# A change to a kernel

A Trainium2 kernel in raw Bass. Each change is traced through the code before it is run; then its result is given, and at the end why.

## The inputs

From the reference program:

~~~python
kernel_name = 'mk_macaron_d2_jaxref_r8_e0b0c8'
~~~

The reference program's inputs, by name, type and shape:

~~~text
L0_attn_x: float32 [4, 512, 128]
L0_attn_wq: float32 [128, 128]
L0_attn_wk: float32 [128, 128]
L0_attn_wv: float32 [128, 128]
L0_attn_out_w: float32 [128, 128]
L0_attn_out_b: float32 [128]
L0_ffn_q_node_w: float32 [15, 128]
L0_ffn_q_node_b: float32 [15]
L0_ffn_q_w1: float32 [16, 128, 64]
L0_ffn_q_b1: float32 [16, 64]
L0_ffn_q_w2: float32 [16, 64, 128]
L0_ffn_q_b2: float32 [16, 128]
L0_ffn_k_node_w: float32 [15, 128]
L0_ffn_k_node_b: float32 [15]
L0_ffn_k_w1: float32 [16, 128, 64]
L0_ffn_k_b1: float32 [16, 64]
L0_ffn_k_w2: float32 [16, 64, 128]
L0_ffn_k_b2: float32 [16, 128]
L0_ffn_v_node_w: float32 [15, 128]
L0_ffn_v_node_b: float32 [15]
L0_ffn_v_w1: float32 [16, 128, 64]
L0_ffn_v_b1: float32 [16, 64]
L0_ffn_v_w2: float32 [16, 64, 128]
L0_ffn_v_b2: float32 [16, 128]
L1_attn_norm_w: float32 [128]
L1_attn_W_in: float32 [128, 512]
L1_attn_conv_w: float32 [256, 4]
L1_attn_conv_b: float32 [256]
L1_attn_W_x: float32 [256, 96]
L1_attn_W_dt: float32 [64, 256]
L1_attn_b_dt: float32 [256]
L1_attn_A_log: float32 [256, 16]
L1_attn_D: float32 [256]
L1_attn_W_out: float32 [256, 128]
L1_ffn_gate_w: float32 [8, 128]
L1_ffn_gate_bias: float32 [8]
L1_ffn_w1: float32 [8, 256, 128]
L1_ffn_w2: float32 [8, 128, 256]
L1_ffn_w3: float32 [8, 256, 128]
L1_ffn_sw1: float32 [256, 128]
L1_ffn_sw2: float32 [128, 256]
L1_ffn_sw3: float32 [256, 128]
~~~

## The kernel

This version passes the check below. Parts that the changes do not touch are left out, as marked.

~~~python
from contextlib import ExitStack
import numpy as np
import concourse.bass as bass
from concourse import mybir
F32 = mybir.dt.float32
F32R = mybir.dt.float32r
BF16 = mybir.dt.bfloat16
ALU = mybir.AluOpType
ACT = mybir.ActivationFunctionType
AX_X = mybir.AxisListType.X
P = 128
T = 512
NT = T // P
BATCHES = 4
PAIRS = BATCHES // 2
LEAVES, LEAF_W, TREES = 16, 64, 3
M1 = LEAVES * LEAF_W // P
STEPS = TREES * M1
EXPERTS, MLPS = 8, 9
MSTEPS = MLPS * 2
HEADS, DH, SLOTS = 16, 8, 6
NSTATE, NHALF = 16, 2
EPS = 1e-5
LEAF_SCALE = float(np.float32(1.0) / np.sqrt(P).astype(np.float32))
HEAD_SCALE = float(1.0 / np.sqrt(np.float32(DH)))
LAYERS = ["ffn", "mha", "ffn", "moe", "mamba", "moe"]
UNITS = [(kind, batch) for kind in LAYERS for batch in range(2)]
COUNT = {kind: sum(1 for u in UNITS if u[0] == kind) for kind in LAYERS}
COUNT["unit"], COUNT["pair"] = len(UNITS), 1
PART_RUNS = [(0, 3, 0), (3, 2, 1), (5, 1, 2)]
QUADS = HEADS // 4
SLOTS_4 = [(0, 0, 4)] + [(qt, h, n) for qt, n in ((1, 2), (2, 1), (3, 1)) for h in range(0, 4, n)]
NS1 = len(SLOTS_4)
STEPS_4 = 2 * NT
NS2 = QUADS * STEPS_4
def heads_plan():
    early, rate = NS1 + 1 + 8, 1.6
    jobs = []
    for quad in range(QUADS):
        jobs += [("slot", quad * NS1 + n) for n in range(NS1)] + [("turn", quad)]
    plan = {-1: jobs[:early]}
    for step in range(NS2):
        at = [int(early + rate * (step + n)) for n in range(2)]
        plan[step] = jobs[at[0]:at[1]]
        if step % STEPS_4 == 5 and step > STEPS_4:
            plan[step].append(("rows", step // STEPS_4 - 1))
    plan[NS2] = [("rows", QUADS - 1)]
    return plan
HEADS_PLAN = heads_plan()
HEADS_JOBS = [job for step in sorted(HEADS_PLAN) for job in HEADS_PLAN[step]]
DVE_STAGES = {0: "stats", 2: "rows", 4: "rms", 6: "low", 8: "first", 10: "second", 12: "third", 13: "scores",
              14: "fourth", 15: "combine", 16: "k first", 17: "row", 18: "k second", 20: "k rest", 22: "k last"}
POOL_STAGES = {0: "guess", 3: "rms", 8: "exp 0", 9: "exp 1", 10: "exp 2", 11: "exp 3"}
ACT_STAGES = {5: "high", 8: "exp 0", 11: "q 0", 13: "q 1", 15: "q 2", 19: "k 0", 21: "k 1", 23: "k 2"}
PE_STAGES = {4: "turn", 7: "first", 9: "second", 11: "third", 13: "fourth", 15: "k first", 16: "weights",
             17: "k second"}
EXPS = [f"exp {t}" for t in range(NT)]
HEAD_PARTS = [f"{side} {c}" for side in "qk" for c in range(3)]
HEAD_ROTATIONS = ["first", "second", "k first", "k second"]
HEAD_RESIDUALS = ["third", "fourth", "k rest", "k last"]
HEAD_LAG = 8
def stage_at(table, i, kind):
    late = ("turn", "high", "low")
    if kind == "mamba":
        table = {n + 2 * (name in late): name for n, name in table.items() if name in late + ("stats", "rows", "rms", "guess")}
    return table.get(i)
MAX_ROW = SLOTS * DH
class Signal:
    def __init__(self, sem, kind, per, step=1):
        self.sem, self.kind, self.per, self.step = sem, kind, per, step
        self.made = 0
    def by(self, instruction):
        self.made += 1
        instruction.then_inc(self.sem, self.step)
    def at(self, k, i):
        assert 0 <= i < self.per and 0 <= k < COUNT[self.kind]
        return (k * self.per + i + 1) * self.step
    def whole(self):
        assert self.made == self.per * COUNT[self.kind], (self.made, self.per, self.kind)
def program(nc, A, out):
    with ExitStack() as ctx:
        def sb(name, shape, dt=F32, stack=ctx):
            return stack.enter_context(nc.sbuf_tensor(name, shape, dt))
        def sem(name):
            return ctx.enter_context(nc.semaphore(name))
        bank = ctx.enter_context(nc.psum_tensor("bank", [P, 8, T], F32))
        fw1 = [sb(f"fw1_{s}", [P, TREES, M1 * P], F32R) for s in "hl"]
        fw2 = [sb(f"fw2_{s}", [P, TREES, M1, P], F32R) for s in "hl"]
        mw = [sb(f"mw_{s}", [P, MLPS, 6, P], F32R) for s in "hl"]
        aw = [sb(f"aw_{s}", [P, 5, P], F32R) for s in "hl"]
        win = [sb(f"win_{s}", [P, 4, P], F32R) for s in "hl"]
        rw = [sb(f"rw_{s}", [P, 96 + EXPERTS], F32R) for s in "hl"]
        biasw = sb("biasw", [P, TREES * (M1 * P + P)], BF16)
        b1w = biasw[:, 0:TREES * M1 * P].rearrange("p (t n) -> p t n", t=TREES)
        b2w = biasw[:, TREES * M1 * P:].rearrange("p (t n) -> p t n", t=TREES)
        owT = sb("owT", [P, P])
        out_b = sb("out_b", [P, P])
        half = sb("half", [P, NT, EXPERTS])
        euler = sb("euler", [P, NT, EXPERTS])
        wx = sb("wx", [P, NHALF, 160])
        wdt = sb("wdt", [64, NHALF, P])
        wout = sb("wout", [P, NHALF, P])
        col = sb("col", [P, 20])
        leaf_thr, node_b, norm_w = (col[:, i:i + 1] for i in range(3))
        conv_w = col[:, 5:13].rearrange("p (m c) -> p m c", m=NHALF)
        conv_b, b_dt, d_skip = col[:, 13:15], col[:, 15:17], col[:, 17:19]
        amat = sb("amat", [P, NHALF, NSTATE])
        gate_b = sb("gate_b", [P, EXPERTS])
        tri = sb("tri", [P, EXPERTS, EXPERTS])
        ident = sb("ident", [P, P])
        cbf = sb("cbf", [P, 3, P], BF16)
        identb, mask_qk, mask_kq = cbf[:, 0, :], cbf[:, 1, :], cbf[:, 2, :]
        tree = sb("tree", [96, TREES, P], BF16)
        pick = sb("pick", [96, 32], BF16)
        X = sb("X", [P, 2, NT, P])
        xn = sb("xn", [P, 2, NT, P])
        xT = [sb(f"xT_{s}", [P, 2, T], F32R) for s in "hl"]
        R = sb("R", [P, 2, TREES, T], BF16)
        xm = [R[:, p, 0:2, :].rearrange("p a t -> p (a t)").bitcast(F32).rearrange("p (t d) -> p t d", t=NT)
              for p in range(2)]
        cmp = [R[:, p, 1:3, :].rearrange("p a t -> p (a t)").bitcast(F32)
               .rearrange("p (c t a b) -> p c t a b", c=2, t=NT, a=EXPERTS) for p in range(2)]
        dbit = sb("dbit", [96, T], BF16)
        st = sb("st", [P, NT, 6])
        mv = sb("mv", [P, NT, 2])
        small = sb("small", [P, 8, NT])
        lnv, y0, ve, y2, rstd, gmax, gsum, grec = (small[:, i, :] for i in range(8))
        gbuf = sb("gbuf", [P, 8, NT, EXPERTS])
        glog, gexp, gsc, gbi, grank, gcmb, gr1, gr2 = (gbuf[:, i] for i in range(8))
        cparts = sb("cparts", [P, NT, 96], BF16)
        s = ExitStack()
        stage_fw1 = sb("stage_fw1", [P, TREES, M1 * P], F32, s)
        stage_fw2 = sb("stage_fw2", [P, TREES, M1, P], F32, s)
        stage_b = sb("stage_b", [P, TREES * (M1 * P + P)], F32, s)
        rest_b = sb("rest_b", [P, TREES * (M1 * P + P)], F32, s)
        stage_m8 = sb("stage_m8", [P, 6 * P], F32, s)
        s.close()
        stage_ma, stage_mb = stage_fw1[:].rearrange("p t n -> p (t n)"), stage_fw2[:].rearrange("p t m d -> p (t m d)")
        spare = R[:].rearrange("p a b t -> p (a b t)").bitcast(F32)
        stage_aw, stage_win, stage_rw = spare[:, 0:640], spare[:, 640:1152], spare[:, 1152:1152 + 96 + EXPERTS]
        mwf = [mw[c][:].rearrange("p e n d -> p (e n d)") for c in range(2)]
        HALF_MW = EXPERTS * 3 * P
        splits = [("fw1_in", [fw1[c][:].rearrange("p t n -> p (t n)") for c in range(2)],
                   stage_fw1[:].rearrange("p t n -> p (t n)")),
                  ("fw2_in", [fw2[c][:].rearrange("p t m d -> p (t m d)") for c in range(2)],
                   stage_fw2[:].rearrange("p t m d -> p (t m d)")),
                  ("small_in", [aw[c][:].rearrange("p n d -> p (n d)") for c in range(2)], stage_aw),
                  ("small_in", [win[c][:].rearrange("p n d -> p (n d)") for c in range(2)], stage_win),
                  ("small_in", [rw[c][:] for c in range(2)], stage_rw),
                  ("small_in", [mwf[c][:, 2 * HALF_MW:] for c in range(2)], stage_m8[:]),
                  ("mwa_in", [mwf[c][:, 0:HALF_MW] for c in range(2)], stage_ma),
                  ("mwb_in", [mwf[c][:, HALF_MW:2 * HALF_MW] for c in range(2)], stage_mb)]
        s = ExitStack()
        f_h = [sb(f"f_h{c}", [P, 4, T], F32R, s) for c in "hl"]
        f_q = [sb(f"f_q{c}", [P, T], F32R, s) for c in "hl"]
        f_k = [sb(f"f_k{c}", [P, T], F32R, s) for c in "hl"]
        f_vT = sb("f_vT", [P, T], F32, s)
        f_v = sb("f_v", [P, NT, P], F32, s)
        f_p = sb("f_p", [P, 2, T], F32, s)
        f_pT = sb("f_pT", [P, NT, T], F32, s)
        f_s = sb("f_s", [P, 5, NT], F32, s)
        s.close()
        s = ExitStack()
        m_sl = sb("m_sl", [P, 2, T], F32, s)
        m_t = sb("m_t", [P, 2, T], F32, s)
        m_h = sb("m_h", [P, 3, T], F32, s)
        m_hh = [sb(f"m_hh{c}", [P, 3, T], F32R, s) for c in "hl"]
        m_yT = sb("m_yT", [P, T], F32, s)
        s.close()
        s = ExitStack()
        a_q = sb("a_q", [P, HEADS // 2, T], BF16, s)
        a_k = sb("a_k", [P, HEADS, T], BF16, s)
        a_v = sb("a_v", [P, NT, HEADS, 32], F32, s)
        a_p = sb("a_p", [P, 4, 2, T], F32, s)
        rope = sb("rope", [P, 2, T], F32, s)
        a_o = sb("a_o", [P, T], F32, s)
        a_mx = sb("a_mx", [P, QUADS, NT, 4], F32, s)
        a_mr = sb("a_mr", [P, NT, 4], F32, s)
        a_mp = sb("a_mp", [P, QUADS, NT, 3, 4], BF16, s)
        a_rec = sb("a_rec", [P, NT, 4], F32, s)
        s.close()
        a_parts = R[:, 0]
        a_rows = R[:, 1, 0:2].rearrange("p a t -> p (a t)").bitcast(F32).rearrange("p (t f) -> p t f", t=NT)
        a_mT = R[0:12, 1, 2]
        def a_rot(p):
            return [xn[:, b].rearrange("p t d -> p (t d)") for b in (p, 1 - p)]
        s = ExitStack()
        n_xp = sb("n_xp", [P, NHALF, T + 4], F32, s)
        n_xc = sb("n_xc", [P, NHALF, T], F32, s)
        n_sz = sb("n_sz", [P, NHALF, T], F32, s)
        n_dtr = sb("n_dtr", [64, T], F32, s)
        n_dt = sb("n_dt", [P, NHALF, T], F32, s)
        n_dtx = sb("n_dtx", [P, NHALF, T], F32, s)
        n_da = sb("n_da", [P, NHALF, T], F32, s)
        n_db = sb("n_db", [P, NHALF, T], F32, s)
# ... lines 196 to 203 left out
        stack_dram = nc.dram_tensor("stack_dram", [2, 2, P // 2, HEADS // 2, T], BF16, kind="Internal").ap()
        max_dram = nc.dram_tensor("max_dram", [QUADS, 12, T], BF16, kind="Internal").ap()
        signals = []
        def sig(name, kind, per, step=1):
            signals.append(Signal(sem(name), kind, per, step))
            return signals[-1]
# ... lines 210 to 216 left out
        bias_dve = sem("bias_dve")
        amat_done = sem("amat_done")
        unit_done = sem("unit_done")
        x_in = sem("x_in")
        x_out = sem("x_out")
        dve_step = sem("dve_step")
        g_var = sig("g_var", "unit", 1)
        g_rsq = sig("g_rsq", "unit", 1)
        r_var = sig("r_var", "mamba", 1)
        r_rsq = sig("r_rsq", "mamba", 1)
        g_xn = sig("g_xn", "unit", 1)
        g_tr = sig("g_tr", "unit", 1)
        g_xh = sig("g_xh", "unit", 1)
        g_xl = sig("g_xl", "unit", 1)
        t_sc = sig("t_sc", "ffn", 1)
        t_bit = sig("t_bit", "ffn", 1)
        t_cnt = sig("t_cnt", "ffn", TREES)
        t_sel = sig("t_sel", "ffn", TREES)
        e_log = sig("e_log", "moe", 1)
        e_sub = sig("e_sub", "moe", 1)
        e_exp = sig("e_exp", "moe", NT)
        e_prt = sig("e_prt", "moe", 1)
        e_tr = sig("e_tr", "moe", 1)
        e_row = sig("e_row", "moe", 1)
        f_s1 = sig("f_s1", "ffn", STEPS)
        f_hi = sig("f_hi", "ffn", STEPS)
        f_lo = sig("f_lo", "ffn", STEPS)
        f_s2 = sig("f_s2", "ffn", STEPS)
        f_evh = sig("f_evh", "ffn", TREES)
        f_evl = sig("f_evl", "ffn", 2)
        f_vtr = sig("f_vtr", "ffn", 1)
        f_vok = sig("f_vok", "ffn", 1)
        f_sco = sig("f_sco", "ffn", NT)
        f_max = sig("f_max", "ffn", NT)
        f_prob = sig("f_prob", "ffn", NT)
        f_ptr = sig("f_ptr", "ffn", NT)
        f_pok = sig("f_pok", "ffn", NT)
        f_pv = sig("f_pv", "ffn", NT)
        m_a = sig("m_a", "moe", MSTEPS)
        m_b = sig("m_b", "moe", MSTEPS)
        m_cr = sig("m_cr", "moe", EXPERTS)
        m_silu = sig("m_silu", "moe", MSTEPS)
        m_ts = sig("m_ts", "moe", 2 * EXPERTS)
        m_hs = sig("m_hs", "moe", MSTEPS)
        m_hi = sig("m_hi", "moe", MSTEPS)
        m_lo = sig("m_lo", "moe", MSTEPS)
        m_s2 = sig("m_s2", "moe", MSTEPS)
        m_y = sig("m_y", "moe", 1)
        m_ytr = sig("m_ytr", "moe", 1)
        a_proj = sig("a_proj", "mha", 4)
        a_took = sig("a_took", "mha", 4)
        a_vpr = sig("a_vpr", "mha", 1)
        a_rotd = sig("a_rotd", "mha", 2)
        a_prt = sig("a_prt", "mha", 6)
        a_res = sig("a_res", "mha", 4)
        a_fill = sig("a_fill", "mha", 3)
        a_vok = sig("a_vok", "mha", 1)
        a_wr = sig("a_wr", "mha", 12, 16)
        a_ldq = [sig(f"a_ldq_{n}", "mha", 1, 16) for n in range(2)]
        a_ldk = [sig(f"a_ldk_{n}", "mha", 2, 16) for n in range(2)]
        a_rld = sig("a_rld", "pair", 1, 16)
        a_s1 = sig("a_s1", "mha", QUADS * NS1)
        a_m1 = sig("a_m1", "mha", QUADS * NS1)
        a_mpt = sig("a_mpt", "mha", QUADS)
        a_mtr = sig("a_mtr", "mha", QUADS)
        a_mok = sig("a_mok", "mha", QUADS)
        a_mwr = sig("a_mwr", "mha", QUADS, 16)
        a_mld = sig("a_mld", "mha", 2 * QUADS, 16)
        a_s2 = sig("a_s2", "mha", NS2)
        a_e2 = sig("a_e2", "mha", NS2)
        a_pv = sig("a_pv", "mha", 4 * NT)
        a_osb = sig("a_osb", "mha", 4)
        a_otr = sig("a_otr", "mha", 4)
        a_norm = sig("a_norm", "mha", 4)
        a_ctr = sig("a_ctr", "mha", 1)
        a_cok = sig("a_cok", "mha", 1)
        a_out = sig("a_out", "mha", 1)
        n_in = sig("n_in", "mamba", 4)
        n_fill = sig("n_fill", "mamba", 1)
        n_xps = sig("n_xps", "mamba", 2)
        n_cvs = sig("n_cvs", "mamba", 2)
        n_sil = sig("n_sil", "mamba", 4)
        n_xdb = sig("n_xdb", "mamba", 2)
        n_dtc = sig("n_dtc", "mamba", 1)
        n_bc1 = sig("n_bc1", "mamba", 1)
        n_bcp = sig("n_bcp", "mamba", 1)
        n_dtp = sig("n_dtp", "mamba", 2)
        n_abss = sig("n_abss", "mamba", 2)
        n_us = sig("n_us", "mamba", 1)
        n_lns = sig("n_lns", "mamba", 1)
        n_a1 = sig("n_a1", "mamba", 1)
        n_lows = sig("n_lows", "mamba", 1)
        n_poss = sig("n_poss", "mamba", 1)
        n_dts = sig("n_dts", "mamba", 1)
        n_dtxs = sig("n_dtxs", "mamba", 1)
        n_br = sig("n_br", "mamba", NSTATE)
        n_cr = sig("n_cr", "mamba", NSTATE)
        n_das = sig("n_das", "mamba", 2 * NSTATE)
        n_csc = sig("n_csc", "mamba", NSTATE)
        n_dbs = sig("n_dbs", "mamba", 2 * NSTATE)
        n_scan = sig("n_scan", "mamba", 2 * NSTATE)
        n_hcs = sig("n_hcs", "mamba", 2 * NSTATE)
        n_ya = sig("n_ya", "mamba", 2 * NSTATE)
        n_y = sig("n_y", "mamba", 1)
        n_o = sig("n_o", "mamba", 1)
        kth = [sum(1 for v in UNITS[:u] if v[0] == UNITS[u][0]) for u in range(len(UNITS))]
        NU = len(UNITS)
        def unit_end(eng, j, u):
            eng.drain().then_inc(unit_done, 1)
            if u < NU - 1:
                eng.wait_ge(unit_done, 4 * (u + 1))
            else:
                eng.wait_ge(pair_done, j + 1)
        def job_bank(i):
            return (4, 5, 2, 3)[i % 4] if i < len(HEADS_PLAN[-1]) - 8 else 4 + i % 2
        def flat(ap):
            return ap.rearrange("p a b -> p (a b)")
        numbers = [x.num for x in (unit_done, x_in, x_out, dve_step)] + [x.sem.num for x in signals]
        assert numbers == list(range(unit_done.num, unit_done.num + len(numbers)))
        block = ctx.enter_context(nc.Block())
        NSMALL = 17
        @block.sync
        def _(sp):
            def load(dst, name, signal, part=slice(None)):
                sp.dma_start(dst, A[name][:, part] if name == "mw" else A[name]).then_inc(arrived[signal], 16)
            load(splits[0][2], "fw1", "fw1_in")
            load(stage_b[:], "bias", "bias_in")
            load(splits[1][2], "fw2", "fw2_in")
            small = [(stage_aw, "aw"), (stage_win, "win"), (stage_rw, "rw")] + \
                    [(t[:], name) for t, name in ((owT, "owT"), (wx, "wx"), (wdt, "wdt"), (wout, "wout"), (col, "col"),
                                                  (amat, "a_log"), (gate_b, "gate_b"), (tri, "tri"), (ident, "ident"),
                                                  (out_b, "out_b"), (cbf, "cbf"), (tree, "tree"), (pick, "pick"))]
            assert len(small) + 1 == NSMALL
            for dst, name in small:
                load(dst, name, "small_in")
            load(stage_m8[:], "mw", "small_in", slice(2 * HALF_MW, None))
            sp.wait_ge(low_done, 1)
            load(stage_ma, "mw", "mwa_in", slice(0, HALF_MW))
            sp.wait_ge(low_done, 2)
            load(stage_mb, "mw", "mwb_in", slice(HALF_MW, 2 * HALF_MW))
            for side, name in enumerate(("q_rows", "k_rows")):
                for odd in range(2):
                    sp.dma_start(stack_dram[side, odd, MAX_ROW:], A[name][:, odd]).then_inc(rows_in, 16)
            sp.wait_ge(rows_in, 64)
            with sp.Fori(0, PAIRS) as j:
                for p in range(2):
                    sp.dma_start(X[:, p], A["x"][bass.ds(j * 2 + p, 1)].rearrange("o t p d -> p (o t) d")) \
                        .then_inc(x_in, 16)
                for u, (kind, p) in enumerate(UNITS):
                    k = kth[u]
                    if kind == "mha":
                        sp.wait_ge(unit_done, 4 * u)
                        sp.wait_ge(a_wr.sem, a_wr.at(k, 11))
                        for n in range(2):
                            pairs = slice(4 * n, 4 * n + 4)
                            a_ldq[n].by(sp.dma_start(a_q[:, pairs], stack_dram[0].rearrange("o r h t -> (o r) h t")[:, pairs]))
                        for quad in range(QUADS):
                            sp.wait_ge(a_mok.sem, a_mok.at(k, quad))
                            a_mwr.by(sp.dma_start(max_dram[quad], a_mT))
                            sp.wait_ge(a_mwr.sem, a_mwr.at(k, quad))
                            for odd in range(2):
                                r = 64 * odd + MAX_ROW
                                a_mld.by(sp.dma_start(a_q[r:r + 3, 2 * quad:2 * quad + 2],
                                                      max_dram[quad].rearrange("(c h o) t -> o c h t", c=3, o=2)[odd]))
                    if u + 1 < NU and UNITS[u + 1][0] == "mha":
                        k = kth[u + 1]
                        if k == 0:
                            sp.wait_ge(unit_done, 4 * u)
                            a_rld.by(sp.dma_start(rope[:], A["rope"]))
                        for side in range(2):
                            sp.wait_ge(a_prt.sem, a_prt.at(k, 3 * side + 2))
                            for slot, n, part in PART_RUNS:
                                for odd in range(2):
                                    src = a_parts[64 * odd:64 * odd + 64]
                                    src = src[:, part:part + 1].to_broadcast([64, n, T]) if side == 0 else src[:, 0:n]
                                    dst = stack_dram[side, odd, DH * slot:DH * (slot + n)]
                                    a_wr.by(sp.dma_start(dst.rearrange("(c d) h t -> (d h) c t", c=n), src))
                sp.wait_ge(unit_done, 4 * NU)
                for p in range(2):
                    sp.dma_start(out[bass.ds(j * 2 + p, 1)].rearrange("o t p d -> p (o t) d"), X[:, p]).then_inc(x_out, 16)
                sp.wait_ge(x_out, 32)
                sp.sem_clear(range(numbers[0], numbers[-1] + 1))
                sp.sem_inc(pair_done, 1)
        @block.gpsimd
        def _(pool):
            pool.memset(half[:], -0.5)
            pool.memset(euler[:], float(np.exp(np.float32(1.0))))
            pool.memset(cparts[:], 0.0).then_inc(setup_done, 1)
            pool.wait_ge(setup_done, 3)
            def prologue(u, stage):
                if u == NU:
                    return
                kind, p = UNITS[u]
                k = kth[u]
                if stage == "guess":
                    pool.wait_ge(g_var.sem, g_var.at(u, 0))
                    g_rsq.by(nc.gpsimd.tensor_tensor(y0, ve, half[:, :, 0], ALU.pow))
                if stage == "rms" and kind == "mamba":
                    pool.wait_ge(r_var.sem, r_var.at(k, 0))
                    r_rsq.by(nc.gpsimd.tensor_tensor(y0, ve, half[:, :, 0], ALU.pow))
                if stage in EXPS and kind == "moe" and UNITS[u - 1][0] == "moe":
                    t = EXPS.index(stage)
                    pool.wait_ge(e_sub.sem, e_sub.at(k, 0))
                    e_exp.by(nc.gpsimd.tensor_tensor(gexp[:, t], euler[:, t], glog[:, t], ALU.pow))
            def hand_over(u, i):
                if u + 1 < NU:
                    prologue(u + 1, stage_at(POOL_STAGES, i, UNITS[u + 1][0]))
            with pool.Fori(0, PAIRS) as j:
                prologue(0, "guess")
                for u, (kind, p) in enumerate(UNITS):
                    k = kth[u]
                    if kind == "ffn":
                        prologue(u + 1, "guess")
                    if kind == "moe":
                        for i in range(MSTEPS):
                            pool.wait_ge(m_hi.sem, m_hi.at(k, i))
                            m_lo.by(nc.gpsimd.tensor_tensor(m_hh[1][:, i % 3, :], m_h[:, i % 3, :],
                                                            m_hh[0][:, i % 3, :].bitcast(F32), ALU.subtract))
                            hand_over(u, i)
                    if kind == "mha":
                        a_fill.by(nc.gpsimd.memset(a_v[:, :, :, DH:32], 1.0))
                        for odd in (1, 0):
                            pool.wait_ge(a_fill.sem, a_fill.at(k, 1 - odd))
                            other = a_k[64 * (1 - odd):64 * (1 - odd) + 64, odd::2]
                            a_fill.by(nc.gpsimd.memset(other.bitcast(F32), 0.0))
                        pool.wait_ge(a_fill.sem, a_fill.at(k, 2))
                        prologue(u + 1, "guess")
                    if kind == "mamba":
                        n_fill.by(nc.gpsimd.memset(n_xp[:, :, 0:3], 0.0))
                        pool.wait_ge(n_us.sem, n_us.at(k, 0))
                        n_a1.by(nc.gpsimd.tensor_scalar(n_low[:], n_u[:], -0.5, 1.0, ALU.mult, ALU.add))
                        pool.wait_ge(n_a1.sem, n_a1.at(k, 0))
                        n_lows.by(nc.gpsimd.tensor_tensor(n_low[:], n_low[:], n_u[:], ALU.mult))
                        for n in range(2 * NSTATE):
                            m = n % 2
                            pool.wait_ge(n_scan.sem, n_scan.at(k, n))
                            pool.wait_ge(n_csc.sem, n_csc.at(k, n // 2))
                            if n >= 2:
                                pool.wait_ge(n_ya.sem, n_ya.at(k, n - 2))
                            n_hcs.by(nc.gpsimd.tensor_tensor(n_hc[:, m, :], n_h[:, m, :], n_cs[:, n // 2 % 2, :],
                                                             ALU.mult))
                            if m == 1:
                                hand_over(u, n // 2)
                    unit_end(pool, j, u)
        @block.scalar
        def _(act):
            def arrival(signal):
                act.wait_ge(arrived[signal], 16 * (NSMALL if signal == "small_in" else 1))
            def bias_part(first, src):
                bias_rows = biasw[first:P]
                nc.scalar.activation(bias_rows, src[first:P], ACT.Copy).then_inc(bias_act, 1)
            for n, (signal, dst, src) in enumerate(splits):
                arrival(signal)
                nc.scalar.activation(dst[0], src, ACT.Copy).then_inc(split_done, 1)
                if n == 0:
                    arrival("bias_in")
                    bias_part(0, stage_b)
                if n == 1:
                    act.wait_ge(bias_dve, 1)
                    bias_part(64, rest_b)
                if n == 5:
                    act.wait_ge(bias_dve, 2)
                    bias_part(96, rest_b)
                    nc.scalar.activation(amat[:], amat[:], ACT.Exp).then_inc(amat_done, 1)
                    act.wait_ge(amat_done, 1)
                    nc.scalar.mul(amat[:], amat[:], -1.0).then_inc(amat_done, 1)
            act.wait_ge(split_done, len(splits))
            act.wait_ge(amat_done, 2)
            act.wait_ge(bias_act, 3)
            act.drain().then_inc(setup_done, 1)
            act.wait_ge(setup_done, 3)
            def prologue(j, u, stage):
                if u == NU:
                    return
                kind, p = UNITS[u]
                k = kth[u]
                if stage == "high":
                    act.wait_ge(g_tr.sem, g_tr.at(u, 0))
                    g_xh.by(act.activation(xT[0][:, p, :], bank[:, 7, :], ACT.Copy,
                                           scale=norm_w if kind == "mamba" else 1.0))
                if stage == "exp 0" and kind == "moe" and UNITS[u - 1][0] != "moe":
                    act.wait_ge(e_sub.sem, e_sub.at(k, 0))
                    for t in range(NT):
                        e_exp.by(act.activation(gexp[:, t], glog[:, t], ACT.Exp))
                if stage in HEAD_PARTS and kind == "mha":
                    side, c = divmod(HEAD_PARTS.index(stage), 3)
                    if c == 0:
                        act.wait_ge(a_rotd.sem, a_rotd.at(k, side))
                    else:
                        act.wait_ge(a_res.sem, a_res.at(k, 2 * side + c - 1))
                    if side == 1 and c == 0:
                        act.wait_ge(a_wr.sem, a_wr.at(k, 5))
                    a_prt.by(act.activation(a_parts[:, c, :], a_rot(p)[0], ACT.Copy))
            def ffn(j, u, k):
                for i in range(STEPS + 1):
                    if i < STEPS:
                        act.wait_ge(f_s1.sem, f_s1.at(k, i))
                        if i >= 4:
                            act.wait_ge(f_s2.sem, f_s2.at(k, i - 4))
                        f_hi.by(act.activation(f_h[0][:, i % 4, :], bank[:, i % 3, :], ACT.Relu))
                    hand_over(j, u, i)
                    if i in (11, 19):
                        t = (11, 19).index(i)
                        act.wait_ge(f_s2.sem, f_s2.at(k, M1 * t + M1 - 1))
                        f_evh.by(act.activation((f_q, f_k)[t][0][:], bank[:, 3 + t, :], ACT.Copy))
                    if i in (21, 23):
                        probs(j, k, (i - 21) // 2)
                    if i == 23:
                        copy_pT(j, k, 0)
                act.wait_ge(f_s2.sem, f_s2.at(k, STEPS - 1))
                f_evh.by(act.activation(f_vT[:], bank[:, 3, :], ACT.Copy))
                copy_pT(j, k, 1)
                probs(j, k, 2)
                copy_pT(j, k, 2)
                probs(j, k, 3)
                copy_pT(j, k, 3)
            def probs(j, k, qt):
                act.wait_ge(f_max.sem, f_max.at(k, qt))
                if qt >= 2:
                    act.wait_ge(f_ptr.sem, f_ptr.at(k, qt - 2))
                f_prob.by(act.activation(f_p[:, qt % 2, :], bank[:, 5, :], ACT.Exp, bias=f_s[:, 1, qt:qt + 1],
                                         scale=LEAF_SCALE, accum_out=f_s[:, 2, qt:qt + 1]))
            def copy_pT(j, k, qt):
                act.wait_ge(f_ptr.sem, f_ptr.at(k, qt))
                f_pok.by(act.activation(f_pT[:, :, qt * P:(qt + 1) * P],
                                        bank[:, 6, :].rearrange("p (t q) -> p t q", t=NT), ACT.Copy))
            def moe(j, u, k):
                for i in range(MSTEPS + 1):
                    if i < MSTEPS:
                        act.wait_ge(m_a.sem, m_a.at(k, i))
                        if i >= 2:
                            act.wait_ge(m_ts.sem, m_ts.at(k, i - 2))
                        m_silu.by(act.activation(m_sl[:, i % 2, :], bank[:, i % 2, :], ACT.Silu))
                    if i >= 1:
                        act.wait_ge(m_hs.sem, m_hs.at(k, i - 1))
                        if i - 1 >= 3:
                            act.wait_ge(m_s2.sem, m_s2.at(k, i - 4))
                        m_hi.by(act.activation(m_hh[0][:, (i - 1) % 3, :], m_h[:, (i - 1) % 3, :], ACT.Copy))
                    hand_over(j, u, i)
                act.wait_ge(m_s2.sem, m_s2.at(k, MSTEPS - 1))
                m_y.by(act.activation(m_yT[:], bank[:, 6, :], ACT.Copy))
            def mha(j, u, k):
                act.wait_ge(a_wr.sem, a_wr.at(k, 11))
                for n in range(2):
                    for odd in range(2):
                        a_ldk[n].by(nc.scalar.dma_start(a_k[64 * odd:64 * odd + 64, 8 * n + odd:8 * n + 8:2],
                                                        stack_dram[1, odd][:, 4 * n:4 * n + 4]))
                hand_over(j, u, 5)
                max_rows(k, 0)
                for s_ in range(NS2):
                    g, kt = s_ // (2 * NT), s_ // 2 % NT
                    w = T - kt * P
                    act.wait_ge(a_s2.sem, a_s2.at(k, s_))
                    if s_ >= 4:
                        act.wait_ge(a_pv.sem, a_pv.at(k, (s_ - 4) // 2))
                    b = 2 * (s_ % 2)
                    a_e2.by(act.activation(a_p[:, s_ % 4, :, 0:w], bank[:, b:b + 2, 0:w], ACT.Exp))
                    if s_ % 8 == 3 and g >= 1:
                        heads_out(k, g - 1)
                    for job, n in HEADS_PLAN[s_]:
                        if job == "turn":
                            max_rows(k, n)
                    if s_ > HEAD_LAG + 5:
                        hand_over(j, u, s_ - HEAD_LAG)
                heads_out(k, 3)
                act.wait_ge(a_ctr.sem, a_ctr.at(k, 0))
                a_cok.by(act.activation(a_o[:], bank[:, 0, :], ACT.Copy))
            def max_rows(k, quad):
                act.wait_ge(a_mtr.sem, a_mtr.at(k, quad))
                if quad >= 1:
                    act.wait_ge(a_mwr.sem, a_mwr.at(k, quad - 1))
                b = job_bank(HEADS_JOBS.index(("turn", quad)))
                a_mok.by(act.activation(a_mT, bank[0:12, b, 0:T // 2].bitcast(BF16), ACT.Copy))
            def heads_out(k, g):
                act.wait_ge(a_pv.sem, a_pv.at(k, NT * g + NT - 1))
                if g >= 1:
                    act.wait_ge(a_otr.sem, a_otr.at(k, g - 1))
                a_osb.by(act.activation(a_o[:], bank[:, 6, :], ACT.Copy))
            def mamba(j, u, k):
                for m in range(2):
                    act.wait_ge(n_in.sem, n_in.at(k, m))
                    n_xps.by(act.activation(n_xp[:, m, 3:3 + T], bank[:, m, :], ACT.Copy))
# ... lines 599 to 627 left out
            def hand_over(j, u, i):
                if u + 1 < NU:
                    prologue(j, u + 1, stage_at(ACT_STAGES, i, UNITS[u + 1][0]))
            with act.Fori(0, PAIRS) as j:
                for stage in ACT_STAGES.values():
                    prologue(j, 0, stage)
                for u, (kind, p) in enumerate(UNITS):
                    {"ffn": ffn, "moe": moe, "mha": mha, "mamba": mamba}[kind](j, u, kth[u])
                    unit_end(act, j, u)
        @block.vector
        def _(dve):
            V = nc.vector
# ... lines 640 to 655 left out
            def step(j, ins):
                steps[0] += 1
                ins.then_inc(dve_step, 1)
                dve.wait_ge(dve_step, steps[0])
            def newton(j):
                step(j, V.tensor_tensor(y2, y0, y0, ALU.mult))
                step(j, V.tensor_tensor(y2, y2, ve, ALU.mult))
                step(j, V.tensor_scalar(y2, y2, -0.5, 1.5, ALU.mult, ALU.add))
                step(j, V.tensor_tensor(rstd, y2, y0, ALU.mult))
            def stats(j, src):
                for t in range(NT):
                    ins = V.bn_stats(st[:, t, :], src[:, t, :])
                step(j, ins)
                for t in range(NT):
                    ins = V.bn_aggr(mv[:, t, :], st[:, t, :])
                step(j, ins)
            def prologue(j, u, stage):
                if u == NU:
                    return
# ... lines 675 to 736 left out
            def per_token(v):
                return v.unsqueeze(2).to_broadcast([P, NT, EXPERTS])
            def scores(j):
                step(j, V.tensor_reduce(gsum, gexp, AX_X, ALU.add))
                step(j, V.reciprocal(grec, gsum))
                step(j, V.tensor_tensor(gsc, gexp, per_token(grec), ALU.mult))
                step(j, V.tensor_tensor(gbi, gsc, gate_b[:].unsqueeze(1).to_broadcast([P, NT, EXPERTS]), ALU.add))
            def ranks(j, cmp):
                full = [P, NT, EXPERTS, EXPERTS]
                other = gbi.unsqueeze(2).to_broadcast(full)
                own = gbi.unsqueeze(3).to_broadcast(full)
                V.tensor_tensor(cmp[:, 0], other, own, ALU.is_gt)
                step(j, V.tensor_tensor(cmp[:, 1], other, own, ALU.is_equal))
                step(j, V.tensor_tensor(cmp[:, 1], cmp[:, 1], tri[:].unsqueeze(1).to_broadcast(full), ALU.mult))
                step(j, V.tensor_tensor(cmp[:, 0], cmp[:, 0], cmp[:, 1], ALU.add))
                step(j, V.tensor_reduce(grank, cmp[:, 0], AX_X, ALU.add))
            def combine(j):
                step(j, V.scalar_tensor_tensor(gcmb, grank, 1.5, gsc, ALU.is_lt, ALU.mult))
                step(j, V.tensor_copy(cparts[:, :, 0:8], gcmb))
                step(j, V.tensor_tensor(gr1, gcmb, cparts[:, :, 0:8], ALU.subtract))
                step(j, V.tensor_copy(cparts[:, :, 32:40], gr1))
                step(j, V.tensor_tensor(gr2, gr1, cparts[:, :, 32:40], ALU.subtract))
                e_prt.by(V.tensor_copy(cparts[:, :, 64:72], gr2))
            def add_rows(j, p, src, scale=1.0):
                V.scalar_tensor_tensor(flat(X[:, p]), src, scale, flat(X[:, p]), ALU.mult, ALU.add)
# ... lines 762 to 785 left out
            def score_max(j, k, qt):
                dve.wait_ge(f_sco.sem, f_sco.at(k, qt))
                step(j, V.tensor_reduce(f_s[:, 0, qt:qt + 1], bank[:, 5, :], AX_X, ALU.max))
                f_max.by(V.tensor_scalar(f_s[:, 1, qt:qt + 1], f_s[:, 0, qt:qt + 1], -LEAF_SCALE, None, ALU.mult))
# ... lines 790 to 806 left out
            def mha(j, u, k, p):
# ... lines 808 to 816 left out
                for s_ in range(NS2):
                    for job, which in HEADS_PLAN[s_]:
                        head_job(j, k, job, which)
                    if s_ >= HEAD_LAG + 7:
                        hand_over(j, u, s_ - HEAD_LAG)
                normalise(j, k, QUADS - 1)
                dve.wait_ge(a_out.sem, a_out.at(k, 0))
                add_rows(j, p, bank[:, 2, :])
            def normalise(j, k, g):
                dve.wait_ge(a_otr.sem, a_otr.at(k, g))
                if g >= 1:
                    dve.wait_ge(a_norm.sem, a_norm.at(k, g - 1))
                src = bank[:, job_bank(HEADS_JOBS.index(("rows", g))), :].rearrange("p (t c w) -> p t c w", t=NT, c=4)
                step(j, V.reciprocal(a_rec[:], src[:, :, :, DH]))
                a_norm.by(V.tensor_tensor(a_rows[:, :, 32 * g:32 * g + 32].rearrange("p t (c d) -> p t c d", d=DH),
                                          src[:, :, :, 0:DH], a_rec[:].unsqueeze(3).to_broadcast([P, NT, 4, DH]),
                                          ALU.mult))
            def rotate(j, k, p, side, c):
                dve.wait_ge(a_rld.sem, a_rld.at(0, 0))
                dve.wait_ge(a_proj.sem, a_proj.at(k, 2 * side + c))
                if side == 1:
                    dve.wait_ge(a_prt.sem, a_prt.at(k, 2))
                full, other = a_rot(p)
                a_took.by(V.scalar_tensor_tensor((full, other)[c], bank[:, 7, :], HEAD_SCALE if side == 0 else 1.0,
                                                 rope[:, c, :], ALU.mult, ALU.mult))
                if c == 1:
                    dve.wait_ge(a_took.sem, a_took.at(k, 2 * side + 1))
                    a_rotd.by(V.tensor_tensor(full, full, other, ALU.add))
            def residual(k, p, side, c):
                dve.wait_ge(a_prt.sem, a_prt.at(k, 3 * side + c))
                a_res.by(V.tensor_tensor(a_rot(p)[0], a_rot(p)[0], a_parts[:, c, :], ALU.subtract))
            def head_job(j, k, job, n):
                if job == "rows":
                    normalise(j, k, n)
                if job == "slot":
                    quad, (qt, h0, nh) = n // NS1, SLOTS_4[n % NS1]
                    w = (qt + 1) * P
                    dve.wait_ge(a_s1.sem, a_s1.at(k, n))
                    src = bank[:, job_bank(HEADS_JOBS.index((job, n))), 0:nh * w].rearrange("p (h w) -> p h w", w=w)
                    a_m1.by(V.tensor_reduce(a_mx[:, quad, qt, h0:h0 + nh], src, AX_X, ALU.max, negate=True))
                    if n % NS1 == NS1 - 1:
                        max_parts(j, k, quad)
            def max_parts(j, k, quad):
                dve.wait_ge(a_m1.sem, a_m1.at(k, quad * NS1 + NS1 - 1))
                step(j, V.tensor_copy(a_mp[:, quad, :, 0, :], a_mx[:, quad]))
                step(j, V.tensor_tensor(a_mr[:], a_mx[:, quad], a_mp[:, quad, :, 0, :], ALU.subtract))
                step(j, V.tensor_copy(a_mp[:, quad, :, 1, :], a_mr[:]))
                step(j, V.tensor_tensor(a_mx[:, quad], a_mr[:], a_mp[:, quad, :, 1, :], ALU.subtract))
                a_mpt.by(V.tensor_copy(a_mp[:, quad, :, 2, :], a_mx[:, quad]))
            def mamba(j, u, k, p):
                V.tensor_tensor(X[:, p], X[:, p], xn[:, p], ALU.add)
# ... lines 868 to 929 left out
            def hand_over(j, u, i):
                if u + 1 < NU:
                    prologue(j, u + 1, stage_at(DVE_STAGES, i, UNITS[u + 1][0]))
            with dve.Fori(0, PAIRS) as j:
                steps[0] = 0
                for stage in DVE_STAGES.values():
                    prologue(j, 0, stage)
                for u, (kind, p) in enumerate(UNITS):
                    {"ffn": ffn, "moe": moe, "mha": mha, "mamba": mamba}[kind](j, u, kth[u], p)
                    unit_end(dve, j, u)
        @block.tensor
        def _(pe):
            mm = nc.tensor.matmul
            pe.wait_ge(setup_done, 3)
            def product(dst, w, x, start=True, stop=True):
                mm(dst, w[0], x[0], start=start, stop=False)
                mm(dst, w[0], x[1], start=False, stop=False)
                return mm(dst, w[1], x[0], start=False, stop=stop)
            def xs(p):
                return [xT[0][:, p, :], xT[1][:, p, :]]
            def rows(dst, src, idn):
                for t in range(NT):
                    ins = nc.tensor.transpose(dst(t), src(t), idn)
                return ins
            def back(b, src):
                return rows(lambda t: bank[:, b, t * P:(t + 1) * P], lambda t: src[:, t * P:(t + 1) * P], ident[:])
            def prologue(j, u, stage):
                if u == NU:
                    return
                kind, p = UNITS[u]
                k = kth[u]
                if stage == "turn":
                    pe.wait_ge(g_xn.sem, g_xn.at(u, 0))
                    src = xm[p] if kind == "mamba" else xn[:, p]
                    g_tr.by(rows(lambda t: bank[:, 7, t * P:(t + 1) * P], lambda t: src[:, t, :], ident[:]))
                if kind == "ffn":
                    if stage == "first":
                        pe.wait_ge(g_xl.sem, g_xl.at(u, 0))
                        t_sc.by(product(bank[0:96, 7, :], [rw[0][:, 0:96], rw[1][:, 0:96]], xs(p)))
                    if stage == "second":
                        pe.wait_ge(t_bit.sem, t_bit.at(k, 0))
                        t_cnt.by(mm(bank[:, 7, :], tree[:, 0, :], dbit[:], start=True, stop=True))
                    if stage in ("third", "fourth"):
                        t = ("third", "fourth").index(stage) + 1
                        pe.wait_ge(t_sel.sem, t_sel.at(k, t - 1))
                        t_cnt.by(mm(bank[:, 7, :], tree[:, t, :], dbit[:], start=True, stop=True))
                if kind == "mha" and stage in HEAD_ROTATIONS:
                    n = HEAD_ROTATIONS.index(stage)
                    if n == 0:
                        pe.wait_ge(g_xl.sem, g_xl.at(u, 0))
                    else:
                        pe.wait_ge(a_took.sem, a_took.at(k, n - 1))
                    a_proj.by(product(bank[:, 7, :], [aw[c][:, n, :] for c in range(2)], xs(p)))
                if kind == "moe":
                    if stage == "first":
                        pe.wait_ge(g_xl.sem, g_xl.at(u, 0))
                        for t in range(NT):
                            x = [xT[c][:, p, t * P:(t + 1) * P] for c in range(2)]
                            ins = product(bank[:, 7, t * EXPERTS:(t + 1) * EXPERTS], x,
                                          [rw[0][:, 96:104], rw[1][:, 96:104]])
                        e_log.by(ins)
                    if stage == "weights":
                        pe.wait_ge(e_prt.sem, e_prt.at(k, 0))
                        tr = bank[0:96, 7, 0:T // 2].bitcast(BF16)
                        e_tr.by(rows(lambda t: tr[:, t * P:(t + 1) * P], lambda t: cparts[:, t, :], identb))
            def ready(j, u):
                kind, p = UNITS[u]
                pe.wait_ge(g_xl.sem, g_xl.at(u, 0))
            def ffn(j, u, k, p):
# ... lines 999 to 1001 left out
                for i in range(STEPS + 2):
# ... lines 1003 to 1023 left out
                    if i == 24:
                        turn(j, k, 0)
                pe.wait_ge(f_evh.sem, f_evh.at(k, 2))
                f_vtr.by(back(3, f_vT))
                score(j, k, 2)
                turn(j, k, 1)
                turn(j, k, 2)
                score(j, k, 3)
                pe.wait_ge(f_vok.sem, f_vok.at(k, 0))
                weigh(j, k, 0)
                weigh(j, k, 1)
                weigh(j, k, 2)
                turn(j, k, 3)
                weigh(j, k, 3)
            def score(j, k, qt):
                if qt == 0:
                    pe.wait_ge(f_evl.sem, f_evl.at(k, 1))
                else:
                    pe.wait_ge(f_prob.sem, f_prob.at(k, qt - 1))
                f_sco.by(product(bank[:, 5, :], [f_q[c][:, qt * P:(qt + 1) * P] for c in range(2)],
                                 [f_k[c][:] for c in range(2)]))
            def turn(j, k, qt):
                pe.wait_ge(f_prob.sem, f_prob.at(k, qt))
                if qt:
                    pe.wait_ge(f_pok.sem, f_pok.at(k, qt - 1))
                f_ptr.by(rows(lambda t: bank[:, 6, t * P:(t + 1) * P],
                              lambda t: f_p[:, qt % 2, t * P:(t + 1) * P], ident[:]))
            def weigh(j, k, qt):
                pe.wait_ge(f_pok.sem, f_pok.at(k, qt))
                for kt in range(NT):
                    ins = mm(bank[:, 4, qt * P:(qt + 1) * P], f_pT[:, kt, qt * P:(qt + 1) * P], f_v[:, kt, :],
                             start=kt == 0, stop=kt == NT - 1)
                f_pv.by(ins)
# ... lines 1057 to 1083 left out
            def mha(j, u, k, p):
# ... lines 1085 to 1090 left out
                hand_over(j, u, 4)
                pe.wait_ge(a_fill.sem, a_fill.at(k, 2))
                pe.wait_ge(a_vok.sem, a_vok.at(k, 0))
                rows_of_half(k, 0)
                for job, which in HEADS_PLAN[-1]:
                    head_job(k, job, which)
                for s_ in range(NS2 + 3):
# ... lines 1098 to 1124 left out
                    if s_ > HEAD_LAG + 6:
                        hand_over(j, u, s_ - HEAD_LAG)
                head_job(k, "rows", QUADS - 1)
                pe.wait_ge(a_norm.sem, a_norm.at(k, 3))
                a_ctr.by(rows(lambda t: bank[:, 0, t * P:(t + 1) * P], lambda t: a_rows[:, t, :], ident[:]))
# ... lines 1130 to 1133 left out
            def rows_of_half(k, n):
                pe.wait_ge(a_ldq[n].sem, a_ldq[n].at(k, 0))
                pe.wait_ge(a_ldk[n].sem, a_ldk[n].at(k, 1))
            def bank_free(k, i):
                if i < len(HEADS_PLAN[-1]) - 8:
                    i -= 2
                if i >= 2:
                    job, n = HEADS_JOBS[i - 2]
                    signal = {"slot": a_m1, "turn": a_mok, "rows": a_norm}[job]
                    pe.wait_ge(signal.sem, signal.at(k, n))
            def head_job(k, job, n):
                i = HEADS_JOBS.index((job, n))
                b = job_bank(i)
                bank_free(k, i)
                if job == "slot":
                    quad, (qt, h0, nh) = n // NS1, SLOTS_4[n % NS1]
                    if quad == 2 and n % NS1 == 0:
                        rows_of_half(k, 1)
                    w = (qt + 1) * P
                    for c in range(nh):
                        h = 4 * quad + h0 + c
                        mm(bank[:, b, c * w:(c + 1) * w], a_q[:, h // 2, qt * P:(qt + 1) * P], a_k[:, h, 0:w],
                           start=True, stop=False)
                        ins = mm(bank[:, b, c * w + qt * P:(c + 1) * w], identb, mask_qk, start=False, stop=True)
                    a_s1.by(ins)
                if job == "turn":
                    pe.wait_ge(a_mpt.sem, a_mpt.at(k, n))
                    tr = bank[0:12, b, 0:T // 2].bitcast(BF16)
# ... lines 1162 to 1203 left out
            def hand_over(j, u, i):
                if u + 1 < NU:
                    prologue(j, u + 1, stage_at(PE_STAGES, i, UNITS[u + 1][0]))
            with pe.Fori(0, PAIRS) as j:
                for stage in PE_STAGES.values():
                    prologue(j, 0, stage)
                for u, (kind, p) in enumerate(UNITS):
                    {"ffn": ffn, "moe": moe, "mha": mha, "mamba": mamba}[kind](j, u, kth[u], p)
# ... lines 1212 to 1251 left out
    def parts(v):
        got = []
        for _ in range(3):
            got.append(v.astype(bf).astype(f))
            v = v - got[-1]
        return got
# ... lines 1258 to 1268 left out
    def by_parity(rows):
        return rows.reshape(16, HEADS // 2, 2, T).transpose(0, 2, 1, 3).astype(bf)
# ... lines 1271 to 1277 left out
    def zeros(*shape):
        return np.zeros(shape, f)
# ... lines 1280 to 1315 left out
    for at, name in ((13, "conv_b"), (15, "b_dt"), (17, "D")):
        col[:, at:at + 2] = a[f"L1_attn_{name}"].reshape(NHALF, P).T
    d["gate_b"] = np.broadcast_to(a["L1_ffn_gate_bias"], (P, EXPERTS))
    d.update(fw1=fw1.reshape(P, -1), fw2=fw2.reshape(P, -1), bias=bias, rw=rw, col=col, mw=mw.reshape(P, -1))
    d["aw"], d["win"] = d["aw"].reshape(P, -1), d["win"].reshape(P, -1)
    return d
def kernel(**inputs):
# ... lines 1323 to 1328 left out
    for name, a in layouts({n: _np.asarray(v) for n, v in inputs.items()}).items():
        a = _np.ascontiguousarray(a)
        arrays[f"in_{name}_dram"] = a
        args[name] = nc.dram_tensor(f"in_{name}_dram", a.shape, _mybir.dt.from_np(a.dtype), kind="ExternalInput").ap()
    out = nc.dram_tensor("out_dram", (BATCHES, NT, P, P), F32, kind="ExternalOutput").ap()
# ... lines 1334 to 1337 left out
~~~

## The check

Each version is built for the chip and then run in the instruction-level simulator with its race detector on. The run must end, and the outputs must be finite and agree with the reference within bounds. A version can fail by a data race, a semaphore race, a deadlock, NaN or inf, wrong values, a read of memory that it has not written, or a refusal by the build. The simulator fills memory that was never written with NaN and refuses most reads of bytes that still belong to an earlier tile. The race detector takes semaphore waits and drains, with what follows from them, as order. Queue order serves between TensorE's matmuls and transposes, except in the row-tile case below; on another engine it does not order a compute instruction's write after an earlier compute instruction's read, whatever the distance. It also counts as data races, when nothing orders them, two engines on one PSUM bank and 32-partition quadrant, reads included; two matmuls from different row tiles of one tiling mode into one bank and quadrant; and two Pool instructions in which different Q7 cores both read or both write the same 16 partitions, the cores being counted from each operand's start partition. A wait on an engine's compute instruction covers its earlier compute instructions. Most reads of SBUF or PSUM bytes last written under another tensor's name are refused, padding included.

## Change 1, to the kernel above

~~~diff
--- before.py
+++ after.py
@@ -34,10 +34,10 @@
 STEPS_4 = 2 * NT
 NS2 = QUADS * STEPS_4
 def heads_plan():
-    early, rate = NS1 + 1 + 8, 1.6
-    jobs = []
+    early, rate = NS1 + 9, 2.0
+    jobs = [("slot", n) for n in range(QUADS * NS1)]
     for quad in range(QUADS):
-        jobs += [("slot", quad * NS1 + n) for n in range(NS1)] + [("turn", quad)]
+        jobs.insert((quad + 1) * NS1 + quad + 2, ("turn", quad))
     plan = {-1: jobs[:early]}
     for step in range(NS2):
         at = [int(early + rate * (step + n)) for n in range(2)]
@@ -369,6 +369,8 @@
                         sp.wait_ge(a_wr.sem, a_wr.at(k, 11))
                         for n in range(2):
                             pairs = slice(4 * n, 4 * n + 4)
+                            if n == 1:
+                                sp.wait_ge(a_ldk[0].sem, a_ldk[0].at(k, 1))
                             a_ldq[n].by(sp.dma_start(a_q[:, pairs], stack_dram[0].rearrange("o r h t -> (o r) h t")[:, pairs]))
                         for quad in range(QUADS):
                             sp.wait_ge(a_mok.sem, a_mok.at(k, quad))
@@ -434,13 +436,12 @@
                                                             m_hh[0][:, i % 3, :].bitcast(F32), ALU.subtract))
                             hand_over(u, i)
                     if kind == "mha":
+                        prologue(u + 1, "guess")
                         a_fill.by(nc.gpsimd.memset(a_v[:, :, :, DH:32], 1.0))
                         for odd in (1, 0):
                             pool.wait_ge(a_fill.sem, a_fill.at(k, 1 - odd))
                             other = a_k[64 * (1 - odd):64 * (1 - odd) + 64, odd::2]
                             a_fill.by(nc.gpsimd.memset(other.bitcast(F32), 0.0))
-                        pool.wait_ge(a_fill.sem, a_fill.at(k, 2))
-                        prologue(u + 1, "guess")
                     if kind == "mamba":
                         n_fill.by(nc.gpsimd.memset(n_xp[:, :, 0:3], 0.0))
                         pool.wait_ge(n_us.sem, n_us.at(k, 0))
~~~

### Trace

1. The diff, hunk by hunk.
   - `heads_plan`: same `early`, rate 1.6 becomes 2.0, and turns 0 to 2 each move two slots later. This touches `HEADS_PLAN`, `HEADS_JOBS`, `job_bank` (banks 2 to 5) and `bank_free`.
   - Sync, mha: a wait on `a_ldk[0]` before the second `a_ldq` load.
   - Pool, mha: `guess` moves ahead of the three memsets, and the closing wait on `a_fill` index 2 goes.

2. The plan by hand. `SLOTS_4` has 1+2+4+4 = 11 entries, so NS1 = 11 and `early` = 20, as before. Inserts fall at 13, 25 and 37; the last asks for 49 in a list of 47 and so lands at 47. There are 48 jobs. `plan[-1]` holds indices 0–19: slots 0–12, turn 0, slots 13–18. Step s then takes 20+2s and 21+2s. Turn 1 is in step 2, turn 2 in step 8, turn 3 in step 13; step 13 is [slot 43, turn 3, rows 0]. Rows 0–3 get indices 48–51. Every job appears once, in order, so the `Signal.at` values still match their increments.

3. Banks. `job_bank` gives (4,5,2,3) for i < 12, then 4+i%2. Does each writer wait for the last reader of its bank?
   - i = 4..11 waits on job i-4, the same bank.
   - i = 12 (bank 4; last user 8) waits on job 10's `a_m1`, which is later in DVE order.
   - i = 13 (turn 0, bank 5; last user 9) waits on job 11's `a_m1`.
   - i ≥ 14 waits on i-2, the same bank: 15 on `a_mok` 0, 27 on `a_mok` 1, 39 on `a_mok` 2, 49 on `a_mok` 3, 50 and 51 on `a_norm` 0 and 1.

4. Job 11 was turn 0 and is now slot 11, read by DVE from bank 3. Second-pass step 1 writes banks 2 and 3; could it overtake that read? PE itself waited for jobs 10 and 11 at i = 12 and 13, both in `plan[-1]`, ahead of the step loop. Bank 3 is free on PE's own order.

5. `a_q`. `a_mld` for quad q writes rows 48–50 and 112–114 of pairs 2q and 2q+1. Turn q follows all 11 slots of quad q; the slots now ahead of it belong to q+1 and read other pairs. Through `a_s1`, `a_m1`, `a_mpt`, `a_mtr` and `a_mok` the write follows the reads. Slot 22 (index 23) still calls `rows_of_half(k, 1)`. `a_mx` and `a_mp` are indexed by quad, and the shared `a_mr` is used only in DVE steps.

6. Can the tighter schedule lock? `max_rows(k, 2)` runs at ACT step 8 after `a_s2` 8 and `a_pv` (8-4)//2 = 2. Index 39, in PE step 9, waits for its `a_mok`. PE's step body is left out; its range `NS2 + 3` fits a lag of three steps, which puts that `a_pv` at PE step 7, before step 9. Turn 1 in step 2 has no `a_pv` wait. At step 13 DVE takes slot 43 and makes `a_mpt` 3 before it waits for rows 0, and PE issues them in that order. Turns precede quad starts 8, 16 and 24 by 6, 8 and 11 steps. No cycle shows.

7. Sync wait: `a_ldk[0].at(k, 1)` is 32 for k = 0 and 64 for k = 1, the total of both DMAs, so an intermediate count cannot meet it. The Trainium skill's DMA page says only the full count means landed. ACT issues those DMAs after `a_wr` 11 alone, which Sync has already passed. No loop.

8. Pool order. After `guess` (128 partitions from 0) comes the `a_v` memset with the same core mapping. The memset at partition 64 maps other cores, but it waits for `a_fill` index 1, which covers everything earlier. The removed wait separated that last memset from `guess`; what follows now is `eng.drain()` in `unit_end`, which orders it. The GPSIMD page's warning about unsynchronised cores is therefore met.

9. Does `guess` first close a cycle? Fills now need `g_var` of u+1. DVE's opening of mha is left out. PE runs `hand_over(j, u, 4)`, which needs `g_xn`, before waiting on `a_fill`; the fill columns `DH:32` are apart from the values, and PE waits on `a_fill` and `a_vok` separately. `X` of the other batch is already final. No printed line makes DVE wait on `a_fill`.

10. Was an order lost, since `g_rsq` used to imply the fills? PE waits for `a_fill` index 2 itself, and the `a_ldk` halves are disjoint from the memsets. The riskiest new access is slot 11 in bank 3, closed by `bank_free` at index 13. The remaining doubt is the unseen DVE opening. The forecast is a pass.

Verdict before the run: it passes the check (chance of passing: 87 in 100).

### Result

The version failed with a semaphore race.

~~~text
SemaphoreRace: SP (I-139) increments semaphore 181:a_mld from 96 to 112 and is not ordered after PE (I-5381)'s wait for it >= 96, which can be met by SP (I-134) (incremented it to 80), SP (I-135) (incremented it to 96) and also by SP (I-135) (incremented it to 96) and this update: on hardware the wait may pass after either.
~~~

## Trying a fix

The message concerns PE's wait for `a_mld` >= 96. Each quad adds 2 x 16, so 96 is `a_mld.at(0, 5)`, quad 2 loaded; SP I-134 and I-135 are quad 2's loads, I-139 is quad 3's first. Quad 3's load waits for `a_mok` 3 and `a_mwr` 3, never for quad 2's loads. At rate 1.6 `turn` 3, index 47, fell in step 16 or later, likely behind PE's wait at quad 2's start. Rate 2.0 puts it in step 13, so that order is lost. Trace step 6 counted such leads only as slack. The repair has to order each quad's increments after the counted ones. A wait on SP does this for quads 1 to 3 and keeps the new plan; moving `turn` back would undo it.

~~~diff
--- before.py
+++ after.py
@@ -377,4 +377,6 @@
                             a_mwr.by(sp.dma_start(max_dram[quad], a_mT))
                             sp.wait_ge(a_mwr.sem, a_mwr.at(k, quad))
+                            if quad >= 1:
+                                sp.wait_ge(a_mld.sem, a_mld.at(k, 2 * quad - 1))
                             for odd in range(2):
                                 r = 64 * odd + MAX_ROW
~~~

Before quad 3's loads SP now waits for 96, the full total of the six loads before them, so I-139 follows I-134 and I-135. Quads 1 and 2 get the same order at 32 and 64. The awaited loads are already issued, so no cycle arises, and no count changes. The remaining risk is a second fault in left-out step lines, such as an order that the earlier turns used to supply; it looks small. Chance of passing: 88 in 100.

The patched version passed the check.

The run confirms the order that the new `a_mld` wait supplies; the patched version was not run on a chip. It cures the fault and keeps the new plan, giving up the overlap of one quad's max-row loads with the next quad's. The waits for quads 1 and 2 were not tested alone. "moving `turn` back would undo it" is too strong: holding back `turn` 3 alone would undo only part. "The repair has to order each quad's increments after the counted ones" is too strict: an order after PE's wait would also serve. Where PE waits was a guess, marked likely, since those lines are left out.

## Why change 1 failed

The Trainium skill's DMA page gives the rule: two DMAs in flight on one semaphore can satisfy a wait before the first has landed. Before the change turn 3 stood in step 17, after quad 2's second pass begins at 2 × `STEPS_4` = 16, so PE's queue had likely passed its wait.

HWDGE also writes 16 − k at once; the slowest dimension here is 3, so likely 13.

The trace in hindsight. Step 6 fell short, although its count is right: "Turns precede quad starts 8, 16 and 24 by 6, 8 and 11 steps." It asked only about cycles. The comparison needed was with the preceding quad's start: turn 3 at step 13 against quad 2's start at 16.

Step 5 followed `a_mld` only as writes to `a_q` rows. Step 7 applied the full-count rule to `a_ldk` alone, although the page's warning about two DMAs in flight fits `a_mld`. The printed Sync loop of the failing version shows `a_mld.by(...)` for every quad with no wait on it, and `sig("a_mld", "mha", 2 * QUADS, 16)` shows a single semaphore, so the placement of turns was what kept successive quads apart. The patched version no longer leans on that placement. Step 10 called slot 11 in bank 3 the riskiest new access; the one that raced was quad 3's load, which the step does not name.

To carry over. When a schedule change moves the job that triggers a DMA, check that its consumer has passed the wait for the previous DMA on the same semaphore before the next one can be issued, or that the next one is ordered after the previous DMA's completion, for instance by a wait on the issuing engine. An earlier start may be what removed that order.
